# Pacing the node-row gathers of the edge-attention stage on the GPSIMD queue

A Trainium2 kernel in raw Bass, reviewed for correctness before it was run.

## The reference

~~~python
import numpy as np
import jax
import jax.numpy as jnp
def _softmax(x, axis=-1):
    return jax.nn.softmax(x, axis=axis)
def _gelu(x):
    return jax.nn.gelu(x, approximate=True)
def _silu(x):
    return jax.nn.silu(x)
def _sigmoid(x):
    return jax.nn.sigmoid(x)
def _layernorm(x, axis=-1, eps=1e-05):
    m = jnp.mean(x, axis=axis, keepdims=True)
    v = jnp.var(x, axis=axis, keepdims=True)
    return (x - m) / jnp.sqrt(v + eps)
def _scatter_add(tgt, idx, src, axis=0):
    return tgt.at[idx].add(src)
def _segment_sum(src, seg, n):
    return jax.ops.segment_sum(src, seg, n)
kernel_name = 'mk_gps_d1_gnn_r8_301588'
def setup_inputs(seed: int=0):
    np.random.seed(seed)
    _w = jnp.asarray
    def _rec_inputs():
        import jax
        import jax.numpy as jnp
        _gk = jax.random.key(seed)
        x = -0.0003713 + 1 * jax.random.normal(jax.random.fold_in(_gk, 1), (12500, 256), jnp.float32)
        src = jax.random.randint(jax.random.fold_in(_gk, 2), (200000,), 0, 12500, jnp.int32)
        dst = jnp.minimum((12500 * jax.random.uniform(jax.random.fold_in(_gk, 3), (200000,)) ** 2.0).astype(jnp.int32), 99999)
        _o = jnp.argsort(dst, stable=True)
        src = src[_o]
        dst = dst[_o]
        return (x, src, dst)
    x, src, dst = _rec_inputs()
    def _L0_gnn_setup():
        import jax, jax.numpy as jnp
        import numpy as np
        N = 6250
        E = 100000
        D = 256
        H = 4
        F = D // H
        def gat_layer(x, src, dst, W, att_src, att_dst, bias):
            n = x.shape[0]
            h = (x @ W).reshape(n, H, F)
            a_src = jnp.sum(h * att_src[None], axis=-1)
            a_dst = jnp.sum(h * att_dst[None], axis=-1)
            e = jax.nn.leaky_relu(a_src[src] + a_dst[dst], 0.2)
            m = jax.ops.segment_max(e, dst, num_segments=n)
            m = jnp.where(jnp.isfinite(m), m, 0.0)
            ex = jnp.exp(e - m[dst])
            denom = jax.ops.segment_sum(ex, dst, num_segments=n)
            alpha = ex / (denom[dst] + 1e-16)
            msg = h[src] * alpha[..., None]
            out = jax.ops.segment_sum(msg, dst, num_segments=n)
            return out.reshape(n, H * F) + bias
        key = jax.random.key(seed)
        ks = jax.random.split(key, 8)
        x = jax.random.normal(ks[0], (N, D), dtype=jnp.float32)
        edge_index = jax.random.randint(ks[1], (2, E), 0, N, dtype=jnp.int32)
        W = jax.random.normal(ks[2], (D, H * F), dtype=jnp.float32) * (1.0 / np.sqrt(D))
        att_src = jax.random.normal(ks[3], (H, F), dtype=jnp.float32) * (1.0 / np.sqrt(F))
        att_dst = jax.random.normal(ks[4], (H, F), dtype=jnp.float32) * (1.0 / np.sqrt(F))
        bias = jnp.zeros((D,), dtype=jnp.float32)
        ln_gamma = jnp.ones((D,), dtype=jnp.float32)
        ln_beta = jnp.zeros((D,), dtype=jnp.float32)
        return {'x': x, 'edge_index': edge_index, 'W': W, 'att_src': att_src, 'att_dst': att_dst, 'bias': bias, 'ln_gamma': ln_gamma, 'ln_beta': ln_beta}
    _L0_gnn_all = _L0_gnn_setup()
    _L0_gnn_in = {k: v for k, v in _L0_gnn_all.items() if k in ('W', 'att_src', 'att_dst', 'bias', 'ln_gamma', 'ln_beta')}
    del _L0_gnn_all
    def _L0_mix_setup():
        import jax, jax.numpy as jnp
        import numpy as np
        EPS_NORM = 1e-06
        EPS_ATTN = 1e-06
        HEADS = 8
        def rmsnorm(x, w):
            ms = jnp.mean(x * x, axis=-1, keepdims=True)
            return w * (x * jax.lax.rsqrt(ms + EPS_NORM))
        def linear_attention(x, w_qkv, w_out, b_out):
            B, N, D = x.shape
            hd = D // HEADS
            qkv = (x @ w_qkv).reshape(B, N, 3, HEADS, hd)
            q, k, v = (qkv[:, :, 0], qkv[:, :, 1], qkv[:, :, 2])
            q = jax.nn.elu(q) + 1.0
            k = jax.nn.elu(k) + 1.0
            kv = jnp.einsum('bnhd,bnhm->bhdm', k, v)
            z = 1.0 / (jnp.einsum('bnhd,bhd->bnh', q, k.sum(axis=1)) + EPS_ATTN)
            out = jnp.einsum('bnhd,bhdm,bnh->bnhm', q, kv, z)
            out = out.reshape(B, N, D)
            return out @ w_out + b_out
        key = jax.random.key(seed)
        ks = jax.random.split(key, 4)
        B, N, D = (16, 1024, 256)
        x = jax.random.normal(ks[0], (B, N, D), dtype=jnp.float32)
        w_norm1 = jnp.ones((D,), dtype=jnp.float32)
        w_qkv = jax.random.normal(ks[1], (D, 3 * D), dtype=jnp.float32) * 0.02
        w_out = jax.random.normal(ks[2], (D, D), dtype=jnp.float32) * 0.02
        b_out = jnp.zeros((D,), dtype=jnp.float32)
        w_norm2 = jnp.ones((D,), dtype=jnp.float32)
        return {'x': x, 'w_norm1': w_norm1, 'w_qkv': w_qkv, 'w_out': w_out, 'b_out': b_out, 'w_norm2': w_norm2}
    _L0_mix_all = _L0_mix_setup()
    _L0_mix_in = {k: v for k, v in _L0_mix_all.items() if k in ('w_norm1', 'w_qkv', 'w_out', 'b_out', 'w_norm2')}
    del _L0_mix_all
    def _L0_ffn_setup():
        import jax, jax.numpy as jnp
        import numpy as np
        E = 8
        K = 2
        D = 256
        H = 512
        DOUT = 256
        EPS = 1e-05
        key = jax.random.key(seed)
        ks = jax.random.split(key, 9)
        s = 0.02
        return {'x': jax.random.normal(ks[0], (4, 1024, D), jnp.float32), 'gamma': 1.0 + 0.05 * jax.random.normal(ks[1], (D,), jnp.float32), 'beta': 0.05 * jax.random.normal(ks[2], (D,), jnp.float32), 'Wr': 0.01 * jax.random.normal(ks[3], (D, E), jnp.float32), 'br': jnp.zeros((E,), jnp.float32), 'W1': s * jax.random.normal(ks[4], (E, D, H), jnp.float32), 'b1': s * jax.random.normal(ks[5], (E, H), jnp.float32), 'W2': s * jax.random.normal(ks[6], (E, H, DOUT), jnp.float32), 'b2': s * jax.random.normal(ks[7], (E, DOUT), jnp.float32)}
    _L0_ffn_all = _L0_ffn_setup()
    _L0_ffn_in = {k: v for k, v in _L0_ffn_all.items() if k in ('gamma', 'beta', 'Wr', 'br', 'W1', 'b1', 'W2', 'b2')}
    del _L0_ffn_all
    return {'x': x, 'src': src, 'dst': dst, 'L0_gnn_W': _L0_gnn_in['W'], 'L0_gnn_att_src': _L0_gnn_in['att_src'], 'L0_gnn_att_dst': _L0_gnn_in['att_dst'], 'L0_gnn_bias': _L0_gnn_in['bias'], 'L0_gnn_ln_gamma': _L0_gnn_in['ln_gamma'], 'L0_gnn_ln_beta': _L0_gnn_in['ln_beta'], 'L0_mix_w_norm1': _L0_mix_in['w_norm1'], 'L0_mix_w_qkv': _L0_mix_in['w_qkv'], 'L0_mix_w_out': _L0_mix_in['w_out'], 'L0_mix_b_out': _L0_mix_in['b_out'], 'L0_mix_w_norm2': _L0_mix_in['w_norm2'], 'L0_ffn_gamma': _L0_ffn_in['gamma'], 'L0_ffn_beta': _L0_ffn_in['beta'], 'L0_ffn_Wr': _L0_ffn_in['Wr'], 'L0_ffn_br': _L0_ffn_in['br'], 'L0_ffn_W1': _L0_ffn_in['W1'], 'L0_ffn_b1': _L0_ffn_in['b1'], 'L0_ffn_W2': _L0_ffn_in['W2'], 'L0_ffn_b2': _L0_ffn_in['b2']}
def reference(x, src, dst, L0_gnn_W, L0_gnn_att_src, L0_gnn_att_dst, L0_gnn_bias, L0_gnn_ln_gamma, L0_gnn_ln_beta, L0_mix_w_norm1, L0_mix_w_qkv, L0_mix_w_out, L0_mix_b_out, L0_mix_w_norm2, L0_ffn_gamma, L0_ffn_beta, L0_ffn_Wr, L0_ffn_br, L0_ffn_W1, L0_ffn_b1, L0_ffn_W2, L0_ffn_b2):
    import jax
    import jax.numpy as jnp
    def _L0_gnn_ref(x, edge_index, W, att_src, att_dst, bias, ln_gamma, ln_beta):
        import jax, jax.numpy as jnp
        import numpy as np
        N = 6250
        E = 100000
        D = 256
        H = 4
        F = D // H
        def gat_layer(x, src, dst, W, att_src, att_dst, bias):
            n = x.shape[0]
            h = (x @ W).reshape(n, H, F)
            a_src = jnp.sum(h * att_src[None], axis=-1)
            a_dst = jnp.sum(h * att_dst[None], axis=-1)
            e = jax.nn.leaky_relu(a_src[src] + a_dst[dst], 0.2)
            m = jax.ops.segment_max(e, dst, num_segments=n)
            m = jnp.where(jnp.isfinite(m), m, 0.0)
            ex = jnp.exp(e - m[dst])
            denom = jax.ops.segment_sum(ex, dst, num_segments=n)
            alpha = ex / (denom[dst] + 1e-16)
            msg = h[src] * alpha[..., None]
            out = jax.ops.segment_sum(msg, dst, num_segments=n)
            return out.reshape(n, H * F) + bias
        n = x.shape[0]
        loops = jnp.arange(n, dtype=edge_index.dtype)
        src = jnp.concatenate([edge_index[0], loops])
        dst = jnp.concatenate([edge_index[1], loops])
        h = gat_layer(x, src, dst, W, att_src, att_dst, bias)
        y = h + x
        mu = jnp.mean(y, axis=-1, keepdims=True)
        var = jnp.mean((y - mu) ** 2, axis=-1, keepdims=True)
        y = (y - mu) / jnp.sqrt(var + 1e-05) * ln_gamma + ln_beta
        return jax.nn.relu(y)
    def _L0_mix_ref(x, w_norm1, w_qkv, w_out, b_out, w_norm2):
        import jax, jax.numpy as jnp
        import numpy as np
        EPS_NORM = 1e-06
        EPS_ATTN = 1e-06
        HEADS = 8
        def rmsnorm(x, w):
            ms = jnp.mean(x * x, axis=-1, keepdims=True)
            return w * (x * jax.lax.rsqrt(ms + EPS_NORM))
        def linear_attention(x, w_qkv, w_out, b_out):
            B, N, D = x.shape
            hd = D // HEADS
            qkv = (x @ w_qkv).reshape(B, N, 3, HEADS, hd)
            q, k, v = (qkv[:, :, 0], qkv[:, :, 1], qkv[:, :, 2])
            q = jax.nn.elu(q) + 1.0
            k = jax.nn.elu(k) + 1.0
            kv = jnp.einsum('bnhd,bnhm->bhdm', k, v)
            z = 1.0 / (jnp.einsum('bnhd,bhd->bnh', q, k.sum(axis=1)) + EPS_ATTN)
            out = jnp.einsum('bnhd,bhdm,bnh->bnhm', q, kv, z)
            out = out.reshape(B, N, D)
            return out @ w_out + b_out
        h = x + linear_attention(rmsnorm(x, w_norm1), w_qkv, w_out, b_out)
        return h + rmsnorm(h, w_norm2)
    def _L0_ffn_ref(x, gamma, beta, Wr, br, W1, b1, W2, b2):
        import jax, jax.numpy as jnp
        import numpy as np
        E = 8
        K = 2
        D = 256
        H = 512
        DOUT = 256
        EPS = 1e-05
        mu = jnp.mean(x, axis=-1, keepdims=True)
        var = jnp.mean(jnp.square(x - mu), axis=-1, keepdims=True)
        xn = (x - mu) * jax.lax.rsqrt(var + EPS) * gamma + beta
        logits = jnp.einsum('bsd,de->bse', xn, Wr) + br
        top_vals, top_idx = jax.lax.top_k(logits, K)
        w = jax.nn.softmax(top_vals, axis=-1)
        w_full = jnp.einsum('bsk,bske->bse', w, jax.nn.one_hot(top_idx, E, dtype=w.dtype))
        y = jnp.zeros(x.shape[:-1] + (DOUT,), x.dtype)
        for e in range(E):
            h = jax.nn.gelu(jnp.einsum('bsd,dh->bsh', xn, W1[e]) + b1[e], approximate=False)
            y_e = jnp.einsum('bsh,hd->bsd', h, W2[e]) + b2[e]
            y = y + y_e * w_full[..., e, None]
        return y
    edge_index = jnp.stack([src, dst])
    xn = _layernorm(x, axis=-1)
    x = x + _L0_gnn_ref(xn, edge_index, L0_gnn_W, L0_gnn_att_src, L0_gnn_att_dst, L0_gnn_bias, L0_gnn_ln_gamma, L0_gnn_ln_beta) + _L0_mix_ref(xn[None], L0_mix_w_norm1, L0_mix_w_qkv, L0_mix_w_out, L0_mix_b_out, L0_mix_w_norm2)[0]
    x = x + _L0_ffn_ref(_layernorm(x, axis=-1)[None], L0_ffn_gamma, L0_ffn_beta, L0_ffn_Wr, L0_ffn_br, L0_ffn_W1, L0_ffn_b1, L0_ffn_W2, L0_ffn_b2)[0]
    return x
_drawn_inputs = setup_inputs
def setup_inputs(seed=0):
    import zlib
    import numpy as np
    out = dict(_drawn_inputs(seed))
    spreads = {'L0_gnn_bias': (0.0, 0.421),
     'L0_gnn_ln_gamma': (1.0, 0.2),
     'L0_gnn_ln_beta': (0.0, 0.394),
     'L0_mix_w_norm1': (1.0, 0.6),
     'L0_mix_b_out': (0.0, 0.1),
     'L0_mix_w_norm2': (1.0, 0.2),
     'L0_ffn_br': (0.0, 0.517)}
    factors = {'L0_gnn_att_dst': 4.408,
     'L0_mix_w_qkv': 8.0,
     'L0_mix_w_out': 8.0,
     'L0_ffn_gamma': 8.0,
     'L0_ffn_beta': 8.0,
     'L0_ffn_Wr': 5.211,
     'L0_ffn_W1': 3.733,
     'L0_ffn_b1': 28.033,
     'L0_ffn_W2': 3.628,
     'L0_ffn_b2': 33.233}
    for name, (base, spread) in spreads.items():
        noise = np.random.default_rng([zlib.crc32(name.encode()), seed]).standard_normal(out[name].shape)
        drawn = base * np.exp(spread * noise) if base else spread * noise
        out[name] = jnp.asarray(drawn.astype(out[name].dtype))
    for name, factor in factors.items():
        out[name] = (out[name] * factor).astype(out[name].dtype)
    return out
~~~

## The kernel before

This version passed the check below.

Parts that the change does not touch are left out, as marked.

~~~python
import math
from contextlib import ExitStack, contextmanager
import concourse.bass as bass
from concourse import mybir
P = 128
N = 12500
D = 256
E = 200000
TILES = (N + P - 1) // P
TAIL = N - (TILES - 1) * P
NP = TILES * P
GH = 4
GF = D // GH
MH = 8
MF = D // MH
C = D // P
SUM = D + GH
ROW = D + 2 * GH
WIDE = D + 4 * GH
G = 4
SPAN = G * P
SUPERS = -(-E // SPAN)
RING = 6
TURN = RING * G
TURNS = -(-SUPERS // RING)
COLS = TURNS * TURN
WINDOWS = TILES
PAIRS = SUPERS + WINDOWS - 1
PAIR_RING = 8
PAIR_HEAD = PAIR_RING
MSGS = 4
EARLY = 3
ENTRY = 4
PARTS = 3
INVERSE_BITS = 10
INVERSE = -(-(1 << INVERSE_BITS) // RING)
SPAN_BITS = SPAN.bit_length() - 1
assert all(x * INVERSE >> INVERSE_BITS == x // RING for x in range(SUPERS))
assert PAIRS % PAIR_RING == 0 and PAIRS <= 512 and SUPERS <= 512
EPART = 125
ECOL = E // EPART
NO_NODE = (1 << 15) - 1
CHUNK = 7
CHUNKS = TILES // CHUNK
X_RING = 4
R_RING = 4
assert CHUNKS * CHUNK == TILES and CHUNKS % 2 == 0
SPREAD = 50.0
FAR = 1e30
EXPERTS = 8
HID = 512
HC = HID // P
EX_RING = 8
EX_HEAD = 12
EX_TILES = (2 * N + EXPERTS * (P - 1)) // P
EX_TILES = EX_HEAD + -(-(EX_TILES - EX_HEAD) // EX_RING) * EX_RING
XW = D + 4
CAP = NP + P
ROW_RING = 3
FREED = -(-EXPERTS * (C * HID + HC * D) // (CHUNK * ROW))
W_LOADS = 5 + 2 * C
EXPERT_LOADS = 16 * (2 * EXPERTS + 1)
# ... lines 63 to 67 left out
ALU = mybir.AluOpType
ACT = mybir.ActivationFunctionType
AX = mybir.AxisListType
RMAX = bass.bass_isa.ReduceOp.max
class Store:
    pass
def allocate(nc, ctx):
    def sb(name, shape, dt=F32):
        return ctx.enter_context(nc.sbuf_tensor(name, shape, dt))
    s = Store()
    s.node_rows = nc.dram_tensor("node_rows", [NP, ROW], F32).ap()
    s.queries = nc.dram_tensor("queries", [NP, D], F32).ap()
    s.src_table = nc.dram_tensor("src_table", [P * COLS, 1], I32).ap()
    s.dst_row = nc.dram_tensor("dst_row", [P * COLS, 1], I16).ap()
    s.src_placed = nc.dram_tensor("src_placed", [P * COLS, 1], I32).ap()
    s.dst_placed = nc.dram_tensor("dst_placed", [P * COLS, 1], I16).ap()
    s.mixed = nc.dram_tensor("mixed", [NP, D], F32).ap()
    s.expert_in = nc.dram_tensor("expert_in", [EXPERTS * CAP + P, XW], F32).ap()
    s.residual = nc.dram_tensor("residual", [NP, D], F32).ap()
    s.turned = nc.dram_tensor("turned", [CHUNKS * P, CHUNK * D], F32).ap()
    s.entry_dram = nc.dram_tensor("entry_dram", [PAIRS * ENTRY], I32).ap()
    s.window_dram = nc.dram_tensor("window_dram", [PAIRS], I32).ap()
    s.before_dram = nc.dram_tensor("before_dram", [SUPERS + 1], I32).ap()
# ... lines 91 to 148 left out
def project(nc, s, x, src_table, dst_row, dst, W, att_src, att_dst, gat_bias, w_norm1, w_qkv):
    with ExitStack() as ctx:
        def sb(name, shape, dt=F32):
            return ctx.enter_context(nc.sbuf_tensor(name, shape, dt))
        def psum(name, shape):
            return ctx.enter_context(nc.psum_tensor(name, shape, F32))
        def sem(name):
            return nc.alloc_semaphore(name=name)
# ... lines 157 to 464 left out
def check_inputs(nc, s, plan):
    with ExitStack() as ctx:
        def sb(name, shape, dt=F32):
            return ctx.enter_context(nc.sbuf_tensor(name, shape, dt))
        spread = sb("i_spread", [P, GH])
        widest = sb("i_widest", [P, 1])
        step = nc.alloc_semaphore(name="i_step")
        signs_ready = nc.alloc_semaphore(name="i_signs_ready")
        reduced = nc.alloc_semaphore(name="i_reduced")
# ... lines 474 to 496 left out
def sort_by_window(nc, s, dst_table):
    with ExitStack() as ctx:
        def sb(name, shape, dt=F32):
            return ctx.enter_context(nc.sbuf_tensor(name, shape, dt))
        def sem(name):
            return nc.alloc_semaphore(name=name)
# ... lines 503 to 522 left out
        ps_rank = ctx.enter_context(nc.psum_tensor("j_ps_rank", [P, 512], F32))
        ps_count = ctx.enter_context(nc.psum_tensor("j_ps_count", [P, 512], F32))
# ... lines 525 to 533 left out
        with nc.Block() as block:
# ... lines 535 to 540 left out
            def _(g):
                with g.If(faulty(g, s, 0) != 0):
# ... lines 543 to 546 left out
                    with g.Fori(0, COLS // 2) as i:
                        for u in range(2):
                            g.wait_ge(placed, i * 2 + (u + 1))
                            g.sem_inc(s.wait_seen, 1)
                            g.indirect_dma_start(s.src_placed, bass.IndirectOffsetOnAxis(ap=entry_i[:, :], axis=0),
                                                 src_now[:, :], None).then_inc(scattered[u], 16)
# ... lines 553 to 571 left out
            def _(v):
                with v.If(faulty(v, s, 0) != 0):
# ... lines 574 to 596 left out
                    STEPS = 9
# ... lines 598 to 627 left out
def plan_pairs(nc, s, plan):
    with ExitStack() as ctx:
        def sb(name, shape, dt=F32):
            return ctx.enter_context(nc.sbuf_tensor(name, shape, dt))
        def sem(name):
            return nc.alloc_semaphore(name=name)
# ... lines 634 to 642 left out
        ps_window = ctx.enter_context(nc.psum_tensor("plan_ps_window", [P, 512], F32))
        ps_crossed = ctx.enter_context(nc.psum_tensor("plan_ps_crossed", [P, 512], F32))
# ... lines 645 to 651 left out
        with nc.Block() as block:
# ... lines 653 to 666 left out
            def _(g):
                g.wait_ge(plan.index_in[0], 16)
                for q in range(EARLY):
                    for k in range(G):
                        g.indirect_dma_start(plan.rows[:, q, k, :], None, s.node_rows,
                                             bass.IndirectOffsetOnAxis(ap=plan.index[:, 0, q * G + k:q * G + k + 1], axis=0)).then_inc(plan.rows_in[q], 16)
            @block.tensor
            def _(pe):
# ... lines 675 to 678 left out
            def _(v):
# ... lines 680 to 701 left out
                v.wait_ge(step, 7)
                v.scalar_tensor_tensor(plan.entry_row[0:1, :, 0], turn_i[0:1, :], -float(RING), super_f[0:1, :], ALU.mult, ALU.add).then_inc(tables, 1)
                v.tensor_copy(plan.entry_row[0:1, :, 3], super_f[0:1, :]).then_inc(tables, 1)
                v.tensor_copy(s.shift[:, :, 0:GH], s.scores[:, :, GH:2 * GH]).then_inc(shifted, 1)
# ... lines 706 to 710 left out
def shift_by_target(nc, s, plan):
    with ExitStack() as ctx:
        def sb(name, shape, dt=F32):
            return ctx.enter_context(nc.sbuf_tensor(name, shape, dt))
        def sem(name):
            return nc.alloc_semaphore(name=name)
# ... lines 717 to 725 left out
        ps_wide = ctx.enter_context(nc.psum_tensor("l_ps_wide", [P, G, 512], F32))
        edges_in = sem("l_edges_in")
        rows_in = sem("l_rows_in")
        step = sem("l_step")
        wide_ready = sem("l_wide_ready")
        turned = sem("l_turned")
        folded = sem("l_folded")
        STEPS = 3 + 2 * G
        with nc.Block() as block:
# ... lines 735 to 745 left out
            def _(g):
                with g.If(faulty(g, s, 1) != 0):
                    with g.Fori(0, PAIRS) as n:
                        g.wait_ge(edges_in, n * 32 + 32)
                        g.sem_inc(s.wait_seen, 1)
                        for k in range(G):
                            g.indirect_dma_start(rows[:, k, :], None, s.node_rows,
                                                 bass.IndirectOffsetOnAxis(ap=index[:, k:k + 1], axis=0)).then_inc(rows_in, 16)
            @block.tensor
            def _(pe):
# ... lines 756 to 763 left out
            def _(v):
                with v.If(faulty(v, s, 1) != 0):
                    v.tensor_copy(peaks[:, :, :], s.scores[:, :, 0:GH]).then_inc(folded, 1)
                    with v.Fori(0, PAIRS) as n:
# ... lines 768 to 771 left out
                        v.tensor_scalar(away[:, :, :], targets[:, :].rearrange("p (g n) -> p g n", g=G), plan.node_id[:, bass.ds(n, 1)], -1.0,
                                        ALU.is_equal, ALU.add).then_inc(step, 1)
                        v.wait_ge(rows_in, n * (16 * G) + 16 * G)
                        v.tensor_copy(wide[:, :, :, :],
                                      rows[:, :, D:D + GH].unsqueeze(3).to_broadcast([P, G, GH, P])).then_inc(wide_ready, 1)
# ... lines 777 to 788 left out
                        v.wait_ge(step, m + (3 + 2 * G))
                        mine = peaks[:, bass.ds(w, 1), :].rearrange("p t h -> p (t h)")
                        v.tensor_tensor(mine, mine, best_of[:, :], ALU.max).then_inc(folded, 1)
                    v.wait_ge(folded, PAIRS + 1)
                    v.tensor_tensor(peaks[:, :, :], peaks[:, :, :], s.scores[:, :, GH:2 * GH], ALU.add).then_inc(step, 1)
                    v.wait_ge(step, PAIRS * STEPS + 1)
                    v.scalar_tensor_tensor(s.shift[:, :, GH:2 * GH], peaks[:, :, :], 0.2, peaks[:, :, :],
                                           ALU.mult, ALU.max).then_inc(step, 1)
KV_FIRST = 4
KV_END = KV_FIRST + 7 * TILES // 3
MIX_FIRST = KV_END + 14
LAST_PAIR = PAIRS - 12
AHEAD = 1.15
def paced():
    at = {}
    for t in range(TILES):
        part = (AHEAD - math.sqrt(AHEAD * AHEAD - 4 * (AHEAD - 1) * t / TILES)) / (2 * (AHEAD - 1))
        at[MIX_FIRST + int((LAST_PAIR - MIX_FIRST) * part)] = t
    return at
KV_AT = {KV_FIRST + 7 * t // 3: t for t in range(TILES)}
MIX_AT = paced()
assert len(MIX_AT) == TILES
assert len(MIX_AT) == TILES
def attend_edges(nc, s, plan, x, w_out, b_out, out):
    with ExitStack() as ctx:
        def sb(name, shape, dt=F32):
            return ctx.enter_context(nc.sbuf_tensor(name, shape, dt))
        def sem(name):
            return nc.alloc_semaphore(name=name)
        targets = sb("targets", [P, RING, SPAN], I16)
        rows, index = plan.rows, plan.index
        ident_h = sb("ident_h", [P, P], BF16)
        reach_parts = sb("reach_parts", [P, TILES, PARTS, 2 * GH], BF16)
        self_w = sb("self_w", [P, TILES, GH])
        hotT = sb("hotT", [P, 2, SPAN], BF16)
        hot = sb("hot", [P, MSGS, SPAN])
        e1 = sb("e1", [P, 2, G, 2 * GH])
        e2 = sb("e2", [P, 2, G, 2 * GH])
        e3 = sb("e3", [P, 2, G, GH])
        e4 = sb("e4", [P, 2, G, GH])
        msg = sb("msg", [P, MSGS, G, SUM])
        blank = sb("c_blank", [P, 1, XW])
        area = sb("area", [P, 10 * D])
        values = sb("values", [P, 2, C, P + 1])
        wo = sb("wo", [P, C, D])
        bout = sb("bout", [1, D])
        bout_parts = sb("bout_parts", [1, PARTS, D], BF16)
        ones_h = sb("ones_h", [1, P], BF16)
        z = sb("z", [P, 2, MH])
        rT = area[:, 0:2 * D].rearrange("p (u n) -> p u n", u=2)
        exps = area[:, 2 * D:4 * D]
        keys = area[:, 4 * D:6 * D].rearrange("p (u n) -> p u n", u=2)
        q_out = area[:, 6 * D:8 * D].rearrange("p (u n) -> p u n", u=2)
        q_in = area[:, 0:2 * D].rearrange("p (u n) -> p u n", u=2)
        x_row = area[:, 2 * D:4 * D].rearrange("p (u n) -> p u n", u=2)
        xn = area[:, 4 * D:6 * D].rearrange("p (u n) -> p u n", u=2)
        hh = area[:, 6 * D:8 * D].rearrange("p (u n) -> p u n", u=2)
        heads = area[:, 8 * D:9 * D]
        headsT = area[:, 9 * D:10 * D]
        reach = area[:, 0:TILES * 2 * GH].rearrange("p (t k) -> p t k", t=TILES)
        self_t = area[:, 4 * D:4 * D + TILES * GH].rearrange("p (t k) -> p t k", t=TILES)
        ps_hot = ctx.enter_context(nc.psum_tensor("ps_hot", [P, 1024], BF16))
        ps_tgt = ctx.enter_context(nc.psum_tensor("ps_tgt", [P, 512], F32))
        ps_w = ctx.enter_context(nc.psum_tensor("ps_w", [P, 512], F32))
        ps_sum = ctx.enter_context(nc.psum_tensor("ps_sum", [P, 2, 512], F32))
        ps_kv = ctx.enter_context(nc.psum_tensor("ps_kv", [P, 512], F32))
        ps_q = ctx.enter_context(nc.psum_tensor("ps_q", [P, 512], F32))
        ps_acc = ctx.enter_context(nc.psum_tensor("ps_acc", [P, 512], F32))
        acc = ps_acc[:, 0:C * (P + 1)].rearrange("p (c n) -> p c n", c=C)
        att = ps_acc[:, 0:C * (P + 4)].rearrange("p (c n) -> p c n", c=C)
        ps_turn = ps_q[:, 0:D]
        ps_out = ps_kv[:, 0:D]
        blank_set = sem("c_blank_set")
        blank_stored = sem("c_blank_stored")
        index_in = plan.index_in
        targets_in = [sem(f"c_targets_in{j}") for j in range(RING)]
        rows_in = plan.rows_in
        arrived = sem("c_arrived")
        slot_free = sem("c_slot_free")
        table_step = sem("c_table_step")
        table_ready = sem("c_table_ready")
        hotT_ready = sem("c_hotT_ready")
        turned = sem("c_turned")
        hot_ready = sem("c_hot_ready")
        tgt_psum = sem("c_tgt_psum")
        tgt_folded = sem("c_tgt_folded")
        scored = sem("c_scored")
        e_ready = sem("c_e_ready")
        e_bounded = sem("c_e_bounded")
        w_ready = sem("c_w_ready")
        den_ready = sem("c_den_ready")
        msg_ready = sem("c_msg_ready")
        sum_psum = sem("c_sum_psum")
        sum_added = sem("c_sum_added")
        self_step = sem("c_self_step")
        self_exp = sem("c_self_exp")
        self_set = sem("c_self_set")
        weights_in = sem("c_weights_in")
        bias_step = sem("c_bias_step")
        bias_split = sem("c_bias_split")
        ones_set = sem("k_ones_set")
        rT_in = [sem(f"k_rT_in{u}") for u in range(2)]
        kv_psum = sem("k_kv_psum")
        bounded = sem("k_bounded")
        expd = sem("k_expd")
        v_ready = sem("k_v_ready")
        keys_ready = sem("k_keys_ready")
        q_ready = sem("k_q_ready")
        acc_done = sem("k_acc_done")
        q_stored = [sem(f"k_q_stored{u}") for u in range(2)]
        kv_parts = sem("k_kv_parts")
        q_in_done = [sem(f"m_q_in{u}") for u in range(2)]
        x_in_done = [sem(f"m_x_in{u}") for u in range(2)]
        xn_ready = sem("m_xn_ready")
        xn_stored = [sem(f"m_xn_stored{u}") for u in range(2)]
        attended = sem("m_attended")
        z_step = sem("m_z_step")
        heads_ready = sem("m_heads_ready")
        headsT_psum = sem("m_headsT_psum")
        headsT_ready = sem("m_headsT_ready")
        out_psum = sem("m_out_psum")
        hh_ready = sem("m_hh_ready")
        mixed_stored = [sem(f"m_mixed_stored{u}") for u in range(2)]
        KV_PARTS = 1 + 2 * 4
        UNROLL = 2 * RING
        LOOPS = SUPERS // UNROLL
        KEEP = RING // 3
        def in_pairs(steps, lag, at=()):
            for n in range(PAIRS + max(lag)):
                for k, step in enumerate(steps):
                    if 0 <= n - lag[k] < PAIRS:
                        step(n - lag[k], (n - lag[k]) % PAIR_RING)
                for table, late, step in at:
                    if n - late in table:
                        step(table[n - late])
        with nc.Block() as block:
            @block.sync
            def _(sp):
                table = s.src_table.rearrange("(p c) o -> p (c o)", p=P)
                def fetch_targets(q):
                    j = q % RING
                    sp.dma_start(targets[:, j, :], s.dst_row[q * SPAN:(q + 1) * SPAN, :].rearrange("n o -> (n o)").partition_broadcast(P))\
                      .then_inc(targets_in[j], 16)
                def fetch_index(turn):
                    sp.dma_start(index[:, turn % 2, :], table[:, turn * TURN:(turn + 1) * TURN]).then_inc(index_in[turn % 2], 16)
                def track(q):
                    j = q % RING
                    turn = q // RING
                    sp.wait_ge(rows_in[j], turn * (16 * G) + 16 * G)
                    sp.wait_ge(targets_in[j], turn * 16 + 16)
                    sp.sem_inc(arrived, 1)
                    if q < KEEP:
                        return
                    before = q - (KEEP - 1)
                    weighed = sp.value_load(plan.pairs_before[before // PAIR_RING:before // PAIR_RING + 1, before % PAIR_RING:before % PAIR_RING + 1],
                                            min_val=1, max_val=PAIRS)
                    sp.wait_ge(msg_ready, weighed)
                    sp.sem_inc(slot_free, 1)
                    if q + RING - KEEP < SUPERS:
                        fetch_targets(q + RING - KEEP)
                    if j == RING - 1 and turn + 2 < TURNS:
                        fetch_index(turn + 2)
                fetch_index(1)
                for q in range(RING):
                    fetch_targets(q)
                sp.dma_start(wo[:, :, :], w_out.rearrange("(c p) n -> p c n", p=P)).then_inc(weights_in, 16)
                sp.dma_start(bout[:, :], b_out.rearrange("(o n) -> o n", o=1)).then_inc(weights_in, 16)
                for q in range(SUPERS):
                    track(q)
            @block.gpsimd
            def _(g):
                g.memset(blank[:, :, :], 0.0).then_inc(blank_set, 1)
                g.wait_ge(blank_set, 1)
                g.iota(blank[:, :, D:D + 1].bitcast(I32).rearrange("p t o -> p (t o)"), [[0, 1]], base=N,
                       channel_multiplier=1).then_inc(blank_set, 1)
                def gather(q, m, two_turns):
                    j = m % RING
                    b = m // RING
                    if j == 0 or isinstance(q, int) and q == EARLY:
                        g.wait_ge(index_in[b], two_turns * 16 + 16)
                        g.sem_inc(s.wait_seen, 1)
                    if not isinstance(q, int) or q >= RING:
                        g.wait_ge(slot_free, q - (RING - 1))
                        g.sem_inc(s.wait_seen, 1)
                    for k in range(G):
                        g.indirect_dma_start(rows[:, j, k, :], None, s.node_rows,
                                             bass.IndirectOffsetOnAxis(ap=index[:, b, j * G + k:j * G + k + 1], axis=0)).then_inc(rows_in[j], 16)
                for m in range(EARLY, UNROLL):
                    gather(m, m, 0)
                with g.Fori(1, LOOPS) as i:
                    for m in range(UNROLL):
                        gather(i * UNROLL + m, m, i)
                for q in range(LOOPS * UNROLL, SUPERS):
                    gather(q, q % UNROLL, q // UNROLL)
            @block.vector
            def _(v):
                v.tensor_copy(ident_h[:, :], s.ident[:, :]).then_inc(table_ready, 1)
                v.tensor_tensor(reach[:, :, 0:GH], s.shift[:, :, 0:GH], s.shift[:, :, GH:2 * GH], ALU.subtract).then_inc(table_step, 1)
                v.scalar_tensor_tensor(reach[:, :, GH:2 * GH], s.shift[:, :, 0:GH], 0.2, s.shift[:, :, GH:2 * GH],
                                       ALU.mult, ALU.subtract).then_inc(table_step, 1)
                v.wait_ge(table_step, 2)
                for q in range(PARTS):
                    v.tensor_copy(reach_parts[:, :, q, :], reach[:, :, :]).then_inc(table_ready, 1)
                    if q + 1 < PARTS:
                        v.wait_ge(table_ready, q + 2)
                        v.tensor_tensor(reach[:, :, :], reach[:, :, :], reach_parts[:, :, q, :], ALU.subtract).then_inc(table_step, 1)
                        v.wait_ge(table_step, q + 3)
                v.tensor_tensor(self_w[:, :, :], s.scores[:, :, 0:GH], s.scores[:, :, GH:2 * GH], ALU.add).then_inc(self_step, 1)
                v.wait_ge(self_step, 1)
                v.scalar_tensor_tensor(self_t[:, :, :], self_w[:, :, :], 0.2, self_w[:, :, :], ALU.mult, ALU.max).then_inc(self_step, 1)
                v.wait_ge(self_step, 2)
                v.tensor_tensor(self_w[:, :, :], self_t[:, :, :], s.shift[:, :, GH:2 * GH], ALU.subtract).then_inc(self_step, 1)
                v.wait_ge(self_step, 3)
                v.tensor_scalar(self_t[:, :, :], self_w[:, :, :], 0.0, None, ALU.min).then_inc(self_step, 1)
                v.memset(values[:, :, :, :], 1.0).then_inc(ones_set, 1)
                v.wait_ge(self_exp, 1)
                v.tensor_copy(s.sums[:, :, D:SUM], self_w[:, :, :]).then_inc(self_set, 1)
                windows = [v.alloc_register(f"window{k}") for k in range(PAIR_RING)]
                slots = [v.alloc_register(f"slot{k}") for k in range(4)]
                arrivals = [v.alloc_register(f"arrival{k}") for k in range(2)]
                unused = v.alloc_register("unused")
                needed = v.alloc_register("needed")
                def slot(j):
                    return v.snap(slots[j % 4], min_val=0, max_val=RING - 1)
                def look_up(n, j):
                    v.load([slots[j % 4], windows[j], arrivals[j % 2], unused],
                           plan.entry[n // PAIR_RING:n // PAIR_RING + 1, 4 * j:4 * j + 4])
                def one_hot(n, j):
                    here = slot(j)
                    v.reg_alu(needed, arrivals[j % 2], 1, ALU.max)
                    v.wait_ge(arrived, v.snap(needed, min_val=1, max_val=SUPERS))
                    from_item(v, tgt_psum, n, 2, n - 1)
                    v.tensor_scalar(hotT[:, j % 2, :], targets[:, bass.ds(here, 1), :].rearrange("p j n -> p (j n)"),
                                    plan.node_id[:, n:n + 1], None, ALU.is_equal).then_inc(hotT_ready, 1)
                def fold(n, j):
                    v.wait_ge(tgt_psum, n + 1)
                    v.tensor_reduce(e1[:, j % 2, :, :],
                                    ps_tgt[:, 0:G * PARTS * 2 * GH].rearrange("p (g q k) -> p g k q", g=G, q=PARTS),
                                    AX.X, ALU.add).then_inc(tgt_folded, 1)
                def score(n, j):
                    here = slot(j)
                    v.wait_ge(tgt_folded, n + 1)
                    v.tensor_tensor(e2[:, j % 2, :, :], rows[:, bass.ds(here, 1), :, D:ROW].rearrange("p j g k -> p (j g) k"),
                                    e1[:, j % 2, :, :], ALU.add).then_inc(scored, 1)
                def leaky(n, j):
                    v.wait_ge(scored, n + 1)
                    v.tensor_tensor(e3[:, j % 2, :, :], e2[:, j % 2, :, 0:GH], e2[:, j % 2, :, GH:2 * GH], ALU.max).then_inc(e_ready, 1)
                def weigh(n, j):
                    here = slot(j)
                    v.wait_ge(w_ready, n + 1)
                    m = msg[:, j % MSGS, :, :]
                    v.tensor_tensor(m[:, :, 0:D].rearrange("p g (h f) -> p g h f", h=GH),
                                    rows[:, bass.ds(here, 1), :, 0:D].rearrange("p j g (h f) -> p (j g) h f", h=GH),
                                    ps_w[:, 0:G * GH].rearrange("p (g h) -> p g h", g=G).unsqueeze(3).to_broadcast([P, G, GH, GF]), ALU.mult).then_inc(msg_ready, 1)
                def own_row(n, j):
                    if n < TILES:
                        own = s.sums[:, n, 0:D].rearrange("p (h f) -> p h f", h=GH)
                        v.tensor_tensor(own, own, self_w[:, n, :].unsqueeze(2).to_broadcast([P, GH, GF]), ALU.mult).then_inc(self_set, 1)
                def add_sum(n, j):
                    w = v.snap(windows[j], min_val=0, max_val=WINDOWS - 1)
                    v.wait_ge(self_set, 1 + min(n + 1, TILES))
                    v.wait_ge(sum_psum, n + 1)
                    from_item(v, sum_added, n, 1, n)
                    dest = s.sums[:, bass.ds(w, 1), 0:SUM].rearrange("p t d -> p (t d)")
                    v.tensor_tensor(dest, dest, ps_sum[:, j % 2, 0:SUM], ALU.add).then_inc(sum_added, 1)
                def elu(t):
                    u = t % 2
                    v.wait_ge(expd, t + 1)
                    if t >= 2:
                        v.wait_ge(acc_done, t - 1)
                        v.wait_ge(q_stored[u], 16 * (t // 2))
                    v.scalar_tensor_tensor(keys[:, u, :], ps_kv[:, 0:D], 0.0, exps[:, 0:D], ALU.max, ALU.add).then_inc(keys_ready, 1)
                    v.scalar_tensor_tensor(q_out[:, u, :], ps_q[:, 0:D], 0.0, exps[:, D:2 * D], ALU.max, ALU.add).then_inc(q_ready, 1)
                def keep_kv(t):
                    if t < TILES - 1:
                        return
                    v.wait_ge(acc_done, TILES)
                    v.memset(s.kv[:, :, :], 0.0).then_inc(kv_parts, 1)
                    v.tensor_copy(ones_h[:, :], s.ones[0:1, :]).then_inc(bias_split, 1)
                    v.wait_ge(weights_in, 32)
                    for q in range(PARTS):
                        v.tensor_copy(bout_parts[:, q, :], bout[:, :]).then_inc(bias_split, 1)
                        if q + 1 < PARTS:
                            v.wait_ge(bias_split, q + 2)
                            v.tensor_tensor(bout[:, :], bout[:, :], bout_parts[:, q, :], ALU.subtract).then_inc(bias_step, 1)
                            v.wait_ge(bias_step, q + 1)
                    v.wait_ge(kv_parts, 1)
                    for j in range(4):
                        a, b = MF * j, MF * (j + 1)
                        v.tensor_copy(s.kv[a:b, :, a:b], acc[a:b, :, a:b]).then_inc(kv_parts, 1)
                        v.tensor_copy(s.kv[a:b, :, P + j:P + j + 1], acc[a:b, :, P:P + 1]).then_inc(kv_parts, 1)
                def divide(t):
                    v.wait_ge(attended, t + 1)
                    v.tensor_scalar(z[:, 0, :].rearrange("p (c j) -> p c j", c=C), att[:, :, P:P + 4], 1e-6, None, ALU.add).then_inc(z_step, 1)
                    v.wait_ge(z_step, 2 * t + 1)
                    v.reciprocal(z[:, 1, :], z[:, 0, :]).then_inc(z_step, 1)
                    v.wait_ge(z_step, 2 * t + 2)
                    if t >= 1:
                        v.wait_ge(headsT_psum, t)
                    v.tensor_tensor(heads.rearrange("p (c j m) -> p c j m", c=C, j=4),
                                    att[:, :, 0:P].rearrange("p c (j m) -> p c j m", j=4),
                                    z[:, 1, :].rearrange("p (c j) -> p c j", c=C).unsqueeze(3).to_broadcast([P, C, 4, MF]),
                                    ALU.mult).then_inc(heads_ready, 1)
                def add_xn(t):
                    u = t % 2
                    v.wait_ge(xn_ready, t + 1)
                    v.wait_ge(out_psum, t + 1)
                    if t >= 2:
                        v.wait_ge(mixed_stored[u], 16 * (t // 2))
                    v.tensor_tensor(hh[:, u, :], ps_out, xn[:, u, :], ALU.add).then_inc(hh_ready, 1)
                def measure(t):
# ... lines 1100 to 1270 left out
def finish(nc, s, x, ln_gamma, ln_beta, w_norm2, gamma, beta, Wr, br, W1, b1, W2, out):
    with ExitStack() as ctx:
        def sb(name, shape, dt=F32):
            return ctx.enter_context(nc.sbuf_tensor(name, shape, dt))
        def psum(name, shape):
            return ctx.enter_context(nc.psum_tensor(name, shape, F32))
        def sem(name):
            return nc.alloc_semaphore(name=name)
        GE = [P, CHUNK, EXPERTS]
# ... lines 1280 to 1390 left out
        with nc.Block() as block:
# ... lines 1392 to 1444 left out
            def _(g):
# ... lines 1446 to 1461 left out
                for c in range(CHUNKS):
# ... lines 1463 to 1470 left out
                    g.wait_ge(slots_ready, c + 1)
                    g.sem_inc(s.wait_seen, 1)
                    for i in range(CHUNK):
                        count = TAIL if c * CHUNK + i == TILES - 1 else P
# ... lines 1475 to 1795 left out
def run_experts(nc, s, b2, out):
    with ExitStack() as ctx:
        def sb(name, shape, dt=F32):
            return ctx.enter_context(nc.sbuf_tensor(name, shape, dt))
        def psum(name):
            return ctx.enter_context(nc.psum_tensor(name, [P, 2, 512], F32))
        def sem(name):
            return nc.alloc_semaphore(name=name)
# ... lines 1804 to 1840 left out
        with nc.Block() as block:
            @block.sync
            def _(sp):
                sp.dma_start(b2_b.rearrange("p e d -> p (e d)"), b2.rearrange("e d -> (e d)").partition_broadcast(P)).then_inc(b2_in, 16)
                sp.sem_inc(adds_done, 1)
                def load(n, j, turn):
                    row = sp.value_load(s.tile_row[0:1, bass.ds(n, 1)], min_val=0, max_val=EXPERTS * CAP)
                    if not isinstance(n, int) or n >= EX_RING:
                        sp.wait_ge(added[j], turn * 16)
                        sp.sem_inc(adds_done, 1)
                    sp.dma_start(rows[:, j, :], s.expert_in[bass.ds(row, P), :]).then_inc(loaded[j], 16)
                in_tiles(sp, [load], [0])
                for n in range(EX_TILES - EX_RING, EX_TILES):
                    sp.wait_ge(added[n % EX_RING], 16 * (n // EX_RING + 1))
                    sp.sem_inc(adds_done, 1)
            @block.gpsimd
            def _(g):
                def add_rows(n, j, turn):
                    before = g.value_load(s.adds_before[0:1, bass.ds(n, 1)], min_val=1, max_val=EX_TILES)
                    g.wait_ge(out_ready, n + 1)
                    g.wait_ge(adds_done, before)
                    g.sem_inc(s.wait_seen, 1)
                    g.indirect_dma_start(out, bass.IndirectOffsetOnAxis(ap=rows[:, j, D:D + 1].bitcast(I32), axis=0),
                                         outs[:, j, :], None, compute_op=ALU.add).then_inc(added[j], 16)
# ... lines 1865 to 1942 left out
def program(nc, x, src_table, dst_row, dst_table, dst, W, att_src, att_dst, gat_bias, ln_gamma, ln_beta, w_norm1, w_qkv, w_out, b_out, w_norm2,
            gamma, beta, Wr, br, W1, b1, W2, b2, out):
    with ExitStack() as ctx:
        def sb(name, shape, dt=F32):
            return ctx.enter_context(nc.sbuf_tensor(name, shape, dt))
# ... lines 1948 to 1950 left out
        s.mix_stat = ctx.enter_context(nc.semaphore("mix_stat"))
        s.wait_seen = ctx.enter_context(nc.semaphore("wait_seen"))
        with stage(nc):
            project(nc, s, x, src_table, dst_row, dst, W, att_src, att_dst, gat_bias, w_norm1, w_qkv)
        with stage(nc), ExitStack() as plan_ctx:
            plan = Plan()
            plan.node_id = plan_ctx.enter_context(nc.sbuf_tensor("pair_node_id", [P, PAIRS], F32))
            plan.entry = plan_ctx.enter_context(nc.sbuf_tensor("pair_entry", [PAIRS // PAIR_RING, PAIR_RING * ENTRY], I32))
            plan.window = plan_ctx.enter_context(nc.sbuf_tensor("pair_window", [PAIRS // PAIR_RING, PAIR_RING], I32))
            plan.pairs_before = plan_ctx.enter_context(nc.sbuf_tensor("pairs_before", [(SUPERS + 1) // PAIR_RING, PAIR_RING], I32))
            plan.rows = plan_ctx.enter_context(nc.sbuf_tensor("rows", [P, RING, G, ROW], F32))
            plan.index = plan_ctx.enter_context(nc.sbuf_tensor("index", [P, 2, TURN], I32))
            plan.rows_in = [nc.alloc_semaphore(name=f"c_rows_in{j}") for j in range(RING)]
            plan.index_in = [nc.alloc_semaphore(name=f"c_index_in{b}") for b in range(2)]
            with ExitStack() as row_ctx:
                plan.count = row_ctx.enter_context(nc.sbuf_tensor("count", [P, 512], F32))
                plan.counts_set = nc.alloc_semaphore(name="b_counts_set")
                plan.entry_row = row_ctx.enter_context(nc.sbuf_tensor("entry_row", [1, PAIRS, ENTRY], I32))
                plan.window_row = row_ctx.enter_context(nc.sbuf_tensor("window_row", [1, PAIRS], I32))
                plan.pairs_before_row = row_ctx.enter_context(nc.sbuf_tensor("pairs_before_row", [1, SUPERS + 1], I32))
# ... lines 1971 to 1982 left out
        with stage(nc):
            s.experts_in = nc.alloc_semaphore(name="x_experts_in")
            finish(nc, s, x, ln_gamma, ln_beta, w_norm2, gamma, beta, Wr, br, W1, b1, W2, out)
            run_experts(nc, s, b2, out)
_INS = ['x', 'src_table', 'dst_row', 'dst_table', 'dst', 'L0_gnn_W', 'L0_gnn_att_src', 'L0_gnn_att_dst', 'L0_gnn_bias', 'L0_gnn_ln_gamma', 'L0_gnn_ln_beta',
        'L0_mix_w_norm1', 'L0_mix_w_qkv', 'L0_mix_w_out', 'L0_mix_b_out', 'L0_mix_w_norm2',
        'L0_ffn_gamma', 'L0_ffn_beta', 'L0_ffn_Wr', 'L0_ffn_br', 'L0_ffn_W1', 'L0_ffn_b1', 'L0_ffn_W2', 'L0_ffn_b2']
_OUTS = [((N + P, D), 'float32')]
def kernel(**inputs):
# ... lines 1992 to 2004 left out
    for name in _INS:
        a = _np.ascontiguousarray(inputs[name])
        arrays[f"in_{name}_dram"] = a
        args.append(nc.dram_tensor(f"in_{name}_dram", a.shape, _mybir.dt.from_np(a.dtype), kind="ExternalInput").ap())
    for i, (shape, dtype) in enumerate(_OUTS):
        args.append(nc.dram_tensor(f"out_{i}_dram", shape, _mybir.dt.from_np(_np.dtype(dtype)), kind="ExternalOutput").ap())
# ... lines 2011 to 2014 left out
~~~

## The change

The edge-attention stage fetches each 512-edge super with four indirect DMAs into a six-slot ring, issued from GPSIMD. The change throttles that stream. Before issuing the gathers of one super, GPSIMD waits until most of the previous super's gathers have landed, so descriptors do not pile up ahead of other traffic. `PACE` sets how often the wait occurs and `LANDED` sets how much of the previous super must have arrived, leaving one gather's worth in flight to keep the DMA engines busy.

~~~diff
--- before.py
+++ after.py
@@ -912,8 +912,10 @@
         KV_PARTS = 1 + 2 * 4
         UNROLL = 2 * RING
         LOOPS = SUPERS // UNROLL
         KEEP = RING // 3
+        PACE = 1
+        LANDED = 16 * (G - 1)
         def in_pairs(steps, lag, at=()):
             for n in range(PAIRS + max(lag)):
                 for k, step in enumerate(steps):
                     if 0 <= n - lag[k] < PAIRS:
@@ -968,8 +970,12 @@
                         g.wait_ge(index_in[b], two_turns * 16 + 16)
                         g.sem_inc(s.wait_seen, 1)
                     if not isinstance(q, int) or q >= RING:
                         g.wait_ge(slot_free, q - (RING - 1))
+                        g.sem_inc(s.wait_seen, 1)
+                    if m % PACE == 0:
+                        last = (m - 1) % RING
+                        g.wait_ge(rows_in[last], two_turns * (32 * G) + (m - 1) // RING * (16 * G) + LANDED)
                         g.sem_inc(s.wait_seen, 1)
                     for k in range(G):
                         g.indirect_dma_start(rows[:, j, k, :], None, s.node_rows,
                                              bass.IndirectOffsetOnAxis(ap=index[:, b, j * G + k:j * G + k + 1], axis=0)).then_inc(rows_in[j], 16)
~~~

## The check

The check is the build for the chip, then a run in the instruction-level simulator with its race detector on. The run must end, and the outputs must be finite and agree with the reference within bounds. The ways it can end:

A. it passes
B. a data race: two accesses to the same memory (SBUF, PSUM or DRAM) that nothing orders, a PSUM bank conflict among them
C. a semaphore race: a wait that different increments can meet, or an increment or clear that is not ordered with a wait and can change what the wait sees
D. deadlock or hang: instructions wait on each other for ever, whether the build finds the cycle, the simulator stops, or the run times out
E. NaN or inf turns up in an output or on the way
F. wrong values: finite, but they differ from the reference by more than the check allows
G. a read of memory that was never written or still holds another tile's data, or an access out of bounds
H. the build refuses the kernel: no space, an operand or instruction that the hardware rules do not allow, or a check of the builder such as low-precision accumulation
I. the chip stops the program with an error

## The review, before the run

**What changed.** Only `gather` on GPSIMD gains a wait. `PACE = 1`, so `m % PACE == 0` holds for every super. The wait is on `rows_in[last]`, with threshold `two_turns * 128 + (m - 1) // RING * 64 + 48`.

**Threshold arithmetic, safe.**
- One super adds 4 × 16 = 64 to its slot's semaphore, and a slot is used twice per unrolled trip, so 128 per trip.
- First trip, `m = 3`: `last = 2`, threshold 48. The three `EARLY` gathers in `plan_pairs` have already been issued on `plan.rows_in[0..2]`.
- `m = 6`: `last = 5`, 5 // 6 = 0, threshold 48. `m = 7`: `last = 0`, threshold 64 + 48 = 112, the second use of slot 0.
- Loop trip `i`, `m = 0`: `last = 5` and (−1) // 6 = −1, so 128i − 64 + 48. The previous super is 12i − 1 in turn 2i − 1, whose base is 128i − 64. This is correct.
- Tail: SUPERS = 391 and LOOPS = 32, so supers 384 to 390 run with `two_turns = 32`. The formula holds.

**Deadlock, safe.** The gathers waited on were issued earlier in the same program order. Once issued they need no further engine action. The threshold is 16 below what they deliver.

**Row buffers, safe.** Reuse of `rows[:, j]` is still guarded by `slot_free`. SP raises it after `sp.wait_ge(msg_ready, weighed)`. The full-arrival wait `sp.wait_ge(rows_in[j], turn * (16 * G) + 16 * G)` is unchanged, and `arrived` still carries it to VectorE. The new wait protects no data.

**Index buffers, safe.** `index_in` and the refetch in `track` are untouched.

**Next-turn increments, safe.** Slot `last` is incremented again only by a later gather on the same engine, behind this wait and behind `slot_free`. SP has already seen the full 64 by then, so no future turn can satisfy this threshold.

**Numerics, PSUM, shapes, space.** No operand, tile or bank changes. `wait_seen` gains 388 increments. The added waits use the same register-expression form as the existing ones.

**Least trusted: the number 48.** `LANDED = 16 * (G - 1)` asks for three quarters of a semaphore that four DMAs share:

`for k in range(G): g.indirect_dma_start(... ).then_inc(rows_in[j], 16)`

No wait separates those four, so all may be in flight together. The value base + 48 can come from gathers 0, 1, 2, or from 0, 1, 3, or any other three. On the chip it can also be reached by partial counts from all four.

The Trainium skill's page "DMA: Bandwidth & Descriptors" says that SDMA engines finish independently, that DMAs on one queue are not ordered in completion, and that an intermediate semaphore value does not say which bytes landed. The wait therefore has no unique set of increments behind it. That is a semaphore race even though no consumer relies on it for data.

The visible DMA waits elsewhere avoid this. `rows_in` on SP waits for the full 64, `weights_in` for the full 32, and `edges_in` for both loads. Streams with several transfers in flight get one semaphore per slot, as in `targets_in[j]` and `loaded[j]`. The new line breaks that discipline on its first execution, at super 3.

The one escape is a checker that treats increments from one GPSIMD DMA queue as completing in order. Then 48 means the first three gathers, and the change passes with the same results. Nothing in the code shows such ordering is granted. Waiting for the full 64, or giving the last gather its own semaphore, would remove the doubt.

**Chances.** A 29%, B 3%, C 62%, D 2%, E 0.5%, F 0.5%, G 0.5%, H 2%, I 0.5%.

Forecast: C

## The result

The version failed with a semaphore race.

~~~text
SemaphoreRace: Pool (I-9684) waits for semaphore $105 c_rows_in3 >= 48, which can be met by Pool (I-9673) (incremented it to 16), Pool (I-9676) (incremented it to 32), Pool (I-9679) (incremented it to 48) and also by Pool (I-9676) (incremented it to 32), Pool (I-9679) (incremented it to 48), Pool (I-9682) (incremented it to 64): on hardware the wait may pass after either.
~~~

## The repair

A later version passed the same check. Against the failing version:

~~~diff
--- before.py
+++ after.py
@@ -908,19 +908,19 @@
         headsT_ready = sem("m_headsT_ready")
         out_psum = sem("m_out_psum")
         hh_ready = sem("m_hh_ready")
         mixed_stored = [sem(f"m_mixed_stored{u}") for u in range(2)]
         KV_PARTS = 1 + 2 * 4
         UNROLL = 2 * RING
         LOOPS = SUPERS // UNROLL
         KEEP = RING // 3
         PACE = 1
-        LANDED = 16 * (G - 1)
+        LANDED = 16 * G
         def in_pairs(steps, lag, at=()):
             for n in range(PAIRS + max(lag)):
                 for k, step in enumerate(steps):
                     if 0 <= n - lag[k] < PAIRS:
                         step(n - lag[k], (n - lag[k]) % PAIR_RING)
                 for table, late, step in at:
                     if n - late in table:
                         step(table[n - late])
         with nc.Block() as block:
~~~

## Why

**The lines.** `LANDED = 16 * (G - 1)` with G = 4 makes the new wait ask for 48 above the slot's base:

`g.wait_ge(rows_in[last], two_turns * (32 * G) + (m - 1) // RING * (16 * G) + LANDED)`

The semaphore is raised by the four gathers of the previous super:

`for k in range(G):` followed by `g.indirect_dma_start(rows[:, j, k, :], ...).then_inc(rows_in[j], 16)`

No wait separates the four gathers. Each adds 16, so together they add 64, and the wait asks for three quarters of that.

**How the message comes about.** The semaphore named is `c_rows_in3` and the threshold is 48. `last = (m - 1) % RING` equals 3 at m = 4. There `two_turns` is 0 and (4 − 1) // 6 is 0, so the threshold is 0 + 0 + 48. This is the wait in front of super 4, in the unrolled head `for m in range(EARLY, UNROLL)`. Super 4 takes neither of the other two waits: j is not 0, q is not `EARLY`, and q is below `RING`.

The four incrementers are super 3's gathers, I-9673, I-9676, I-9679 and I-9682. In the simulated run they took the count to 16, 32, 48 and 64. The detector finds that the first three give 48, and that the last three also give 48 if the first is late. Both sets satisfy the wait, so it does not say which gathers are done. The Trainium skill's page "DMA: Bandwidth & Descriptors" gives the reason this is real: sharing a queue or an engine does not order completion, and only the full count tells that data has landed.

The same partial threshold stands in every later trip, since `PACE = 1` makes `m % PACE == 0` always true.

**The repair.** One line changes: `LANDED = 16 * G`. The threshold at m = 4 becomes 64, which only all four gathers together can reach. A later gather cannot supply the count either. The next gather into that slot is issued by the same engine, after this wait, and also behind `g.wait_ge(slot_free, q - (RING - 1))`. So exactly one set of increments meets the wait, on every trip.

The new wait cannot block for ever. The four gathers it needs stand earlier in GPSIMD's code, and nothing further is asked of that engine for them to land. The repaired version passed the check.

This is a cure, not a silencing, because the wait now has one meaning. The price is in pacing: the next super's gathers are no longer issued while one gather of the previous super may still be in flight. No timing is shown. `PACE = 1`, which stands unchanged beside it, plays no part in the repair.

**Not settled.** Super 3's own wait, on `rows_in[2]`, is the first that the changed code executes, and it also asks for 48 out of 64. The tool's single report is not about it. Its increments come from the `EARLY` gathers in `plan_pairs`, in an earlier block. Giving each gather its own semaphore would keep three-of-four pacing with unambiguous waits; not run.

## On a chip

On a chip the wait could pass after different gathers, or after partial counts of all four, as the Trainium skill's page "DMA: Bandwidth & Descriptors" states for an intermediate semaphore value. By the code shown, that alters only when the next gathers are issued: VectorE's reads of the rows follow SP's full-count wait `sp.wait_ge(rows_in[j], turn * (16 * G) + 16 * G)`, and slot reuse follows `slot_free`. Wrong data is therefore not expected, and no chip run is shown.

## The review in hindsight

The review was right. The step that decided it was "The value base + 48 can come from gathers 0, 1, 2, or from 0, 1, 3, or any other three." The tool names two such triples, the first three and the last three. The review also left one escape open, a checker that takes DMAs of one GPSIMD queue as completing in order; the result closed it. Its first suggested remedy, waiting for the full 64, is the repair that passed.

One detail is not confirmed by the report: "The new line breaks that discipline on its first execution, at super 3." The reported wait is on `c_rows_in3`, which by `last = (m - 1) % RING` belongs to super 4. The review had itself worked out that super 3 waits on `rows_in[2]`, fed by the `EARLY` gathers of `plan_pairs` in another block. That wait also asks for 48 of 64, so it does depart from the full-count discipline; the tool's single report is not about it.

## What to carry to other kernels

When several DMAs in flight increment one semaphore, wait only for the sum of all of them; a smaller value can be met by more than one set of completions. Check this wherever a throttle or "mostly landed" threshold is added, even if no data depends on the wait, because the race detector objects to the ambiguity itself. Then check that no later DMA on the same semaphore can supply part of that count.
